# A change to a kernel

A Trainium2 kernel in raw Bass. Each change is traced through the code before it is run; then its result is given, and at the end why.

## The inputs

The reference program's inputs, by name, type and shape:

~~~text
x: float32 [2048, 256]
adj: float32 [2048, 2048]
L0_gnn_weight: float32 [256, 256]
L2_gnn_Wq: float32 [256, 256]
L2_gnn_bq: float32 [256]
L2_gnn_Wk: float32 [256, 256]
L2_gnn_bk: float32 [256]
L2_gnn_Wv: float32 [256, 256]
L2_gnn_bv: float32 [256]
L3_gnn_Wks: float32 [8, 256, 64]
L3_gnn_Wqs: float32 [8, 256, 64]
L3_gnn_Wvs: float32 [8, 256, 64]
L3_gnn_Wo: float32 [8, 64, 256]
~~~

## The kernel

This version passes the check below. Parts that the changes do not touch are left out, as marked.

~~~python
import concourse.bass as bass
from concourse import mybir
from contextlib import ExitStack
F32 = mybir.dt.float32
F32R = mybir.dt.float32r
I32 = mybir.dt.int32
ALU = mybir.AluOpType
ACT = mybir.ActivationFunctionType
AX = mybir.AxisListType
P = 128
N = 2048
D = 256
TILES = N // P
DC = D // P
BLK = 512
CHUNKS = N // BLK
SUB = BLK // P
HELD = 4
HEADS = 8
KD = 64
HK = HEADS * KD
LN_EPS = 1e-5
EDGE_EPS = 1e-12
ATT_SCALE = float(D) ** -0.5
HEAD_SCALE = float(KD) ** -0.5
IDENTITY_BIAS = 0.01
MASK_VAL = 1e16
LOWEST = -3.0e38
Z_LAG = 3
FLAG_STEPS = 10
NORMS_BOUND = (1e8 / (D * HEAD_SCALE)) ** 2
def active(t, lag, count=TILES):
    return not isinstance(t, int) or lag <= t < count + lag
def wait(eng, sem, value):
    if not isinstance(value, int) or value > 0:
        eng.wait_ge(sem, value)
def own_instruction(eng, held):
    eng.sem_inc(held, 1)
def over_tiles(eng, step, lag=0, count=TILES, peel=2, slots=2, tail=0):
    for t in range(peel):
        step(t, t % slots)
    with eng.Fori(peel // slots, (count - tail) // slots) as group:
        for s in range(slots):
            step(group * slots + s, s)
    for t in range(count - tail, count + lag):
        step(t, t % slots)
def loaded(t, s, slots=2):
    return (t - s) * (16 // slots) + 16
def tile_cols(t):
    return bass.ds(t * P, P)
def f32(ap):
    return ap.bitcast(F32)
def build(nc, x, xT, adj, adjT, adj_diag, w0, wqT, bq, wkT, bk, wvT, bv, hwk, hwq, hwv, hwvT, hwo, hwo_rows,
          ident_in, out):
    with ExitStack() as ctx:
        def sb(name, shape, dt=F32):
            return ctx.enter_context(nc.sbuf_tensor(name, shape, dt))
        def sem(name):
            return ctx.enter_context(nc.semaphore(name))
        X = sb("X", [P, TILES, D])
        XT = sb("XT", [P, DC, N])
        opA_hi = sb("opA_hi", [P, TILES, D], F32R)
        opA_lo = sb("opA_lo", [P, TILES, D], F32R)
        with nc.sbuf_tensor("opB_hi", [P, TILES, D], F32R) as opB_hi, \
                nc.sbuf_tensor("opB_lo", [P, TILES, D], F32R) as opB_lo, \
                nc.sbuf_tensor("edges", [P, CHUNKS, BLK], F32R) as edges:
            pass
        X2 = sb("X2", [P, TILES, D])
        incidences = sb("incidences", [P, 2, N])
        heads = sb("heads", [P, N])
        keyT_hi = sb("keyT_hi", [P, DC, N], F32R)
        keyT_lo = sb("keyT_lo", [P, DC, N], F32R)
        raw = sb("raw", [P, 2, N])
        part_hi = sb("part_hi", [P, CHUNKS, BLK], F32R)
        part_lo = sb("part_lo", [P, CHUNKS, BLK], F32R)
        w0_sb = sb("w0_sb", [P, DC, D])
        wqT_sb = sb("wqT_sb", [P, DC, D])
        wkT_sb = sb("wkT_sb", [P, DC, D])
        wvT_sb = sb("wvT_sb", [P, DC, D])
        bq_sb = sb("bq_sb", [P, DC])
        bk_sb = sb("bk_sb", [P, DC])
        bv_sb = sb("bv_sb", [P, D])
        stage = sb("stage", [P, 2, HK * D // P])
        wvo_sb = sb("wvo_sb", [P, DC, D])
        ident = sb("ident", [P, P])
        ident_r = sb("ident_r", [P, P], F32R)
        ones = sb("ones", [P, P])
        ones_r = sb("ones_r", [P, 1], F32R)
# ... lines 89 to 115 left out
        xT_tile = sb("xT_tile", [P, 2, DC, P])
# ... lines 117 to 131 left out
        psum = ctx.enter_context(nc.psum_tensor("psum", [P, 8, BLK], F32))
# ... lines 133 to 142 left out
        held_columns = bank[0][:, 0:2]
        edges_flat = edges[:, :, :].rearrange("p q n -> p (q n)")
        xw_out = [bank[(v + 2) % 4][:, 0:D] for v in range(4)]
        wvo_out = [bank[3][:, c * D:(c + 1) * D] for c in range(DC)]
        totals = bank[2][0:1, 0:4]
        acc_weighted = [wide[:, s, 0:D] for s in range(2)]
        rc_out = [wide[:, 2 + s, 0:P] for s in range(2)]
        inc = [incidences[:, k, :] for k in range(2)]
        HALF = N // 2
        xT_out1 = bank[0][:, 0:D].rearrange("p (c q) -> p c q", c=DC)
        key_out = bank[1][:, 0:D].rearrange("p (c q) -> p c q", c=DC)
        value_out = bank[2][:, 0:D]
        q_out = bank[3][:, 0:D].rearrange("p (c q) -> p c q", c=DC)
        xT_out2 = bank[3][:, D:2 * D].rearrange("p (c q) -> p c q", c=DC)
        attended = bank[2][:, 0:D]
        mixed = bank[2][:, D:2 * D]
        mixed_last = wide[:, 0, 0:D]
        def mixed_of(u):
            return mixed_last if isinstance(u, int) and u >= TILES - 3 else mixed
        ident_in_sem, x_in = sem("ident_in"), [sem(f"x_in{k}") for k in range(2)]
        xT_in, w_in, stage_vo_in, stage_qk_in = (sem(n) for n in ("xT_in", "w_in", "stage_vo_in", "stage_qk_in"))
        row_in = [sem(f"row_in{s}") for s in range(4)]
        row_summed, row_counted = sem("row_summed"), sem("row_counted")
        held_lo_done, held_summed, held_row, held_column, held_taken = (
            sem(n) for n in ("held_lo", "held_summed", "held_row", "held_column", "held_taken"))
        dve_held, pe_held = sem("dve_held"), sem("pe_held")
        consts, ones_ready, ident_ready = sem("consts"), sem("ones_ready"), sem("ident_ready")
        xw_done, wvo_ps, wvo_ready = sem("xw_done"), sem("wvo_ps"), sem("wvo_ready")
        norms_done, degree_step, flag_step = sem("norms_done"), sem("degree_step"), sem("flag_step")
        deg1_done, dinv_done, rcount_done = sem("deg1_done"), sem("dinv_done"), sem("rcount_done")
        z_hi, z_lo, totals_done = sem("z_hi"), sem("z_lo"), sem("totals_done")
        def named(prefix, names):
            return {n: sem(f"{prefix}_{n}") for n in names.split()}
        L0 = named("l0", "in0 in1 hi lo chunk_used acc branch y stats mv veps rstd xn")
        L1 = named("l1", "in0 in1 rc_diag rc_ps heads inc acc y stats mv veps rstd xn rows "
                         "signs xT_ps xT xT_all key_ps key_hi key_lo value_ps value value_hi value_lo")
        L2 = named("l2", "in0 in1 q_ps qf q_hi q_lo scores masked mx nmax exp tr_ps w_hi w_lo attended "
                         "rsum y stats mv veps rstd xn rows xT_ps xT xT_all mixed "
                         "y3 stats3 mv3 veps3 rstd3 out stored0 stored1")
        G = named("l3", "weights key_ps key_hi key_lo value_ps value_hi value_lo adj_in q_ps qf q_hi q_lo "
                        "scores penalty taken masked mx exp tr_ps w_hi w_lo attended rsum head head_t_ps head_t mixed "
                        "added stats mv veps rstd normed stored0 stored1 zeroed")
        head_wq, head_wk, head_wv = (stage[:, 0, k * DC * KD:(k + 1) * DC * KD].rearrange("p (c k) -> p c k", c=DC)
                                     for k in range(3))
        head_wo = stage[0:KD, 1, 0:D]
        head_key_hi, head_key_lo = keyT_hi[0:KD, 0, :], keyT_lo[0:KD, 0, :]
        head_value_hi, head_value_lo = opA_hi[:, :, 0:KD], opA_lo[:, :, 0:KD]
        head_qf, head_q_hi, head_q_lo = qf[0:KD, 0, :], q_hi[0:KD, 0, :], q_lo[0:KD, 0, :]
        head_key_out = wide[0:KD, :, :]
        head_value_out = [bank[2 + k][:, :].rearrange("p (t k) -> p t k", t=TILES // 2) for k in range(2)]
        head_q_out = bank[3][0:KD, 0:P]
        head_attended = bank[2][:, 0:KD]
        head_padded = vf[:, 0:P]
        head_T_out, head_T = bank[3][:, 0:P], qf[:, 1, :]
        head_mixed = bank[2][:, 0:D]
        scores_sb, adj_sb = raw[:, 0, :], raw[:, 1, :]
        def needed(eng):
            eng.wait_ge(flag_step, FLAG_STEPS)
            return eng.value_load(flag_int[0:1, 0:1], min_val=0, max_val=2 * N * N + 1) >= 1
        def heads_and_tiles(eng, per_head, per_tile):
            with eng.Fori(0, HEADS) as h:
                per_head(h)
                with eng.Fori(0, TILES) as t:
                    per_tile(h * TILES + t, t)
        def operand_tiles(t, s):
            if not isinstance(t, int) or t > HELD + 2:
                return [(t - Z_LAG, (s - Z_LAG) % 4)]
            return [(v, v) for v in {HELD: (0,), HELD + 1: (1,), HELD + 2: (2, 3)}.get(t, ())]
        def next_split(t, s):
            if not isinstance(t, int) or HELD + 2 <= t < TILES:
                return [(t - HELD, s, q) for q in range(CHUNKS)]
            return [(0, 0, q) for q in range(CHUNKS)] if t == 0 else [None] * CHUNKS
        def late_split(t):
            return [(1, 1, q) for q in range(CHUNKS) if t == q + 1] if isinstance(t, int) else []
        def score_order(u):
            return (0, 2, 1, 3) if isinstance(u, int) and u == 0 else range(CHUNKS)
# ... lines 219 to 222 left out
        def _(sp):
            def rows(t, s):
                wait(sp, row_summed, t - 3)
                wait(sp, row_counted, t - 3)
                held = isinstance(t, int) and t < HELD
                sp.dma_start(row_slot[s], (adjT if held else adj)[tile_cols(t), :]).then_inc(row_in[s], 16)
            over_tiles(sp, rows, peel=4, slots=4)
            def blocks0(n, s):
                if isinstance(n, int) and n < 2:
                    sp.wait_ge(row_summed, TILES - 3 + n)
                    sp.wait_ge(row_counted, TILES - 3 + n)
                wait(sp, L0["lo"], (n - 1) * CHUNKS)
                sp.dma_start(raw[:, s, :], adjT[tile_cols(n + HELD), :]).then_inc(L0[f"in{s}"], 16)
                if isinstance(n, int) and n < 2:
                    sp.wait_ge(row_summed, TILES - 1 + n)
                    sp.wait_ge(row_counted, TILES - 1 + n)
                    half = slice(n * TILES // 2, (n + 1) * TILES // 2)
                    sp.dma_start(X[:, half, :], x[:, half, :]).then_inc(x_in[n], 16)
                if isinstance(n, int) and n == 1:
                    for dst, src in later_weights:
                        sp.dma_start(dst, src).then_inc(w_in, 16)
            over_tiles(sp, blocks0, count=TILES - HELD)
            def blocks1(t, s):
                if isinstance(t, int) and t < 2:
                    sp.wait_ge(L0["lo"], (TILES - HELD - 1 + t) * CHUNKS)
                wait(sp, L1["inc"], (t - 1) * 2)
                wait(sp, L1["signs"], t - 1)
                sp.dma_start(raw[:, s, :], adjT[tile_cols(t), :]).then_inc(L1[f"in{s}"], 16)
            over_tiles(sp, blocks1)
            def attention(t, s):
                if active(t, 4):
                    u = t - 4
                    sp.wait_ge(L2["out"], u + 1)
                    sp.dma_start(out[tile_cols(u), :], out_tile[:, s, :]).then_inc(L2[f"stored{s}"], 16)
                if active(t, 0):
                    if isinstance(t, int) and t < 2:
                        sp.wait_ge(L1["inc"], (TILES - 1 + t) * 2)
                        sp.wait_ge(L1["signs"], TILES - 1 + t)
                    wait(sp, L2["tr_ps"], (t - 1) * CHUNKS)
                    sp.dma_start(raw[:, s, :], adj[tile_cols(t), :]).then_inc(L2[f"in{s}"], 16)
            over_tiles(sp, attention, lag=4, peel=4)
            for s in range(2):
                sp.wait_ge(L2[f"stored{s}"], 16 * TILES // 2)
            with sp.If(needed(sp)):
                def weights(h):
                    sp.wait_ge(G["added"], h * TILES + 1)
                    for dst, src in ((head_wq, hwq), (head_wk, hwk), (head_wv, hwv)):
                        sp.dma_start(dst, src.rearrange("p (c h k) -> p c h k", c=DC, h=HEADS)[:, :, h, :])\
                            .then_inc(G["weights"], 16)
                    sp.dma_start(head_wo, hwo_rows[bass.ds(h * KD, KD), :]).then_inc(G["weights"], 16)
                def adjacency(n, t):
                    sp.wait_ge(G["taken"], n + 1)
                    sp.dma_start(adj_sb, adj[tile_cols(t), :]).then_inc(G["adj_in"], 16)
                heads_and_tiles(sp, weights, adjacency)
                with sp.Fori(0, TILES // 2) as pair:
                    for s in range(2):
                        sp.wait_ge(G["normed"], pair * 2 + s + 1)
                        sp.dma_start(out[tile_cols(pair * 2 + s), :], out_tile[:, s, :])\
                            .then_inc(G[f"stored{s}"], 16)
                for s in range(2):
                    sp.wait_ge(G[f"stored{s}"], 16 * TILES // 2 + 16)
        @block.gpsimd
        def _(pool):
            nc.gpsimd.memset(minus_half[:, :], -0.5).then_inc(consts, 1)
            nc.gpsimd.memset(ones[:, :], 1.0).then_inc(consts, 1)
            nc.gpsimd.memset(sums[:, :], 0.0).then_inc(consts, 1)
            nc.gpsimd.memset(ln_eps[:, :], LN_EPS).then_inc(consts, 1)
            nc.gpsimd.memset(below_one[:, :], -(1.0 - 2.0 ** -24)).then_inc(consts, 1)
            pool.wait_ge(consts, 5)
            def degree(t, s):
                one = bass.ds(t, 1)
                if isinstance(t, int) and t < HELD:
                    pool.wait_ge(held_taken, t + 1)
                else:
                    pool.wait_ge(row_summed, t + 1)
                nc.gpsimd.tensor_tensor(deg1[:, one], deg[:, one], ones[:, 0:1], ALU.add).then_inc(deg1_done, 1)
                pool.wait_ge(deg1_done, t + 1)
                nc.gpsimd.tensor_tensor(dinv[:, one], deg1[:, one], minus_half[:, 0:1], ALU.pow)\
                    .then_inc(dinv_done, 1)
            over_tiles(pool, degree, peel=HELD)
            pool.wait_ge(degree_step, 1)
            nc.gpsimd.tensor_tensor(rcount[:, :], count_safe[:, :], minus_half[:, :], ALU.pow)\
                .then_inc(rcount_done, 1)
            def norm_scale(L, t, s):
                pool.wait_ge(L["mv"], t + 1)
                nc.gpsimd.tensor_tensor(veps[:, s, :], mv[:, s, 1:2], ln_eps[:, :], ALU.add).then_inc(L["veps"], 1)
                pool.wait_ge(L["veps"], t + 1)
                nc.gpsimd.tensor_tensor(rstd[:, s, :], veps[:, s, :], minus_half[:, 0:1], ALU.pow)\
                    .then_inc(L["rstd"], 1)
            def keep_rows(L, t, s):
                pool.wait_ge(L["xn"], t + 1)
                nc.gpsimd.tensor_copy((X2 if L is L1 else X)[:, t, :], xn[:, s, :]).then_inc(L["rows"], 1)
            def step0(t, s):
                norm_scale(L0, t, s)
            over_tiles(pool, step0)
            def step1(t, s):
                norm_scale(L1, t, s)
                keep_rows(L1, t, s)
                pool.wait_ge(L1["xT"], t + 1)
                nc.gpsimd.tensor_copy(XT[:, :, tile_cols(t)], xT_tile[:, s, :, :]).then_inc(L1["xT_all"], 1)
            over_tiles(pool, step1)
            def step2(t, s):
                if active(t, 1):
                    u = t - 1
                    pool.wait_ge(L2["mv3"], u + 1)
                    nc.gpsimd.tensor_tensor(veps3[:, :], mv3[:, 1:2], ln_eps[:, :], ALU.add)\
                        .then_inc(L2["veps3"], 1)
                    pool.wait_ge(L2["veps3"], u + 1)
                    nc.gpsimd.tensor_tensor(rstd3[:, :], veps3[:, :], minus_half[:, 0:1], ALU.pow)\
                        .then_inc(L2["rstd3"], 1)
                if active(t, 0):
                    norm_scale(L2, t, s)
                    keep_rows(L2, t, s)
                if active(t, 1):
                    u = t - 1
                    pool.wait_ge(L2["xT"], u + 1)
                    nc.gpsimd.tensor_copy(XT[:, :, tile_cols(u)], xT_tile[:, 1 - s, :, :]).then_inc(L2["xT_all"], 1)
            over_tiles(pool, step2, lag=1)
            with pool.If(needed(pool)):
                with pool.Fori(0, TILES) as t:
                    pool.wait_ge(G["mv"], t + 1)
                    nc.gpsimd.tensor_tensor(veps3[:, :], mv3[:, 1:2], ln_eps[:, :], ALU.add).then_inc(G["veps"], 1)
                    pool.wait_ge(G["veps"], t + 1)
                    nc.gpsimd.tensor_tensor(rstd3[:, :], veps3[:, :], minus_half[:, 0:1], ALU.pow)\
                        .then_inc(G["rstd"], 1)
        @block.scalar
        def _(act):
# ... lines 350 to 356 left out
            def degree(t, s):
                if isinstance(t, int) and t < HELD:
                    act.wait_ge(row_in[s], loaded(t, s, 4))
                    nc.scalar.activation(held_hi[t], row_slot[s], ACT.Copy).then_inc(row_summed, 1)
                elif active(t, 0):
                    act.wait_ge(row_in[s], loaded(t, s, 4))
                    wait(act, row_summed, t)
                    nc.scalar.activation(sign_out[:, :], row_slot[s], ACT.Copy,
# ... lines 365 to 376 left out
            def head_diagonal(t, s):
                wait(act, L1["rc_ps"], t - 1)
                nc.scalar.activation(diag_rc[:, s, :], ident[:, :], ACT.Copy, scale=rcount[:, bass.ds(t, 1)])\
                    .then_inc(L1["rc_diag"], 1)
            over_tiles(act, degree, lag=Z_LAG, peel=8, slots=4)
            act.wait_ge(row_summed, TILES)
            def weight_norms():
                act.wait_ge(L1["signs"], 4)
                act.wait_ge(stage_qk_in, 32)
                for s in range(2):
                    wait(act, norms_done, s)
                    nc.scalar.activation(sign_out[:, 0:HK * DC], stage[:, s, :], ACT.Square,
                                         accum_out=sums[:, 1 + s:2 + s]).then_inc(norms_done, 1)
                act.wait_ge(norms_done, 2)
            def split_hi(L, t, s, q):
                if q == 0:
                    act.wait_ge(L[f"in{s}"], loaded(t, s))
                wait(act, L["chunk_used"], (t - 1) * CHUNKS + q + 1)
                nc.scalar.activation(part_hi[:, q, :], raw[:, s, q * BLK:(q + 1) * BLK], ACT.Copy)\
                    .then_inc(L["hi"], 1)
            def step0(t, s):
                if isinstance(t, int) and t == HELD:
                    act.wait_ge(rcount_done, 1)
                    for k in range(2):
                        head_diagonal(k, k)
                for chunk in next_split(t, s):
                    if chunk:
                        split_hi(L0, *chunk)
                if isinstance(t, int) and 1 <= t <= HELD:
                    u = t - 1
                    act.wait_ge(L0["acc"], u + 1)
                    wait(act, L0["y"], u)
                    nc.scalar.activation(branch[:, :], held_acc[u], ACT.Relu, scale=dinv[:, u:u + 1])\
                        .then_inc(L0["branch"], 1)
                for chunk in late_split(t):
                    split_hi(L0, *chunk)
                if isinstance(t, int) and t == 1:
                    act.wait_ge(wvo_ready, DC)
                    for k, src in ((0, hwq), (1, hwk)):
                        act.dma_start(stage[:, k, :], src).then_inc(stage_qk_in, 16)
            over_tiles(act, step0, lag=2, peel=HELD + 2)
            act.wait_ge(w_in, 16 * len(later_weights))
            def queries_hi(t):
                act.wait_ge(L2["qf"], DC * (t + 1))
                wait(act, L2["scores"], t * CHUNKS)
                nc.scalar.activation(q_hi[:, :, :], qf[:, :, :], ACT.Copy).then_inc(L2["q_hi"], 1)
            def step1(t, s):
                for q in range(CHUNKS):
                    if q == 1 and isinstance(t, int) and t == TILES + 1:
                        queries_hi(0)
                    if q == 0 and active(t, 3):
                        w = t - 3
                        act.wait_ge(L1["xT_ps"], w + 1)
                        wait(act, L1["value_ps"], w - 1)
                        wait(act, L1["xT_all"], w - 1)
                        nc.scalar.activation(xT_tile[:, 1 - s, :, :], xT_out1, ACT.Copy).then_inc(L1["xT"], 1)
                    if q == 1 and active(t, 0):
                        act.wait_ge(L1[f"in{s}"], loaded(t, s))
                        wait(act, L1["signs"], t)
                        nc.scalar.activation(sign_out[:, :], raw[:, s, :], ACT.Sign, bias=below_one[:, :],
                                             accum_out=signs[:, bass.ds(t, 1)]).then_inc(L1["signs"], 1)
                    if q == 1 and active(t, 0, TILES - 2):
                        head_diagonal(t + 2, s)
                    if q == 2 and active(t, 3):
                        w = t - 3
                        act.wait_ge(L1["key_ps"], w + 1)
                        for c in range(DC):
                            nc.scalar.activation(keyT_hi[:, c, tile_cols(w)], key_out[:, c, :], ACT.Identity,
                                                 bias=bk_sb[:, c:c + 1]).then_inc(L1["key_hi"], 1)
                        act.wait_ge(L1["value"], w + 1)
                        nc.scalar.activation(opA_hi[:, w, :], vf[:, :], ACT.Copy).then_inc(L1["value_hi"], 1)
                if isinstance(t, int) and t == 3:
                    weight_norms()
            over_tiles(act, step1, lag=3, peel=4, tail=2)
            def weights_hi(u, q):
                act.wait_ge(L2["tr_ps"], u * CHUNKS + q + 1)
                wait(act, L2["attended"], (u - 1) * CHUNKS + q + 1)
                nc.scalar.activation(part_hi[:, q, :], bank[q % 2][:, :], ACT.Copy).then_inc(L2["w_hi"], 1)
            def step2(t, s):
                if active(t, 2):
                    weights_hi(t - 2, 0)
                    weights_hi(t - 2, 1)
                if isinstance(t, int) and t == 1:
                    queries_hi(1)
                if active(t, 1):
                    u = t - 1
                    act.wait_ge(L2["nmax"], u + 1)
                    wait(act, L2["rsum"], u - 1)
                    nc.scalar.activation(raw[:, 1 - s, :], raw[:, 1 - s, :], ACT.Exp, bias=nmax[:, 1 - s, :],
                                         accum_out=wsum[:, 1 - s, :]).then_inc(L2["exp"], 1)
                if active(t, 0) and not (isinstance(t, int) and t < 2):
                    queries_hi(t)
                if active(t, 2):
                    weights_hi(t - 2, 2)
                if active(t, 3):
                    u = t - 3
                    act.wait_ge(L2["xT_ps"], u + 1)
                    wait(act, L2["mixed"], u - 1)
                    wait(act, L2["xT_all"], u - 1)
                    act.wait_ge(L2["qf"], DC * (t + 1) if active(t, 0) else DC * TILES)
                    nc.scalar.activation(xT_tile[:, 1 - s, :, :], xT_out2, ACT.Copy).then_inc(L2["xT"], 1)
                if active(t, 2):
                    weights_hi(t - 2, 3)
            over_tiles(act, step2, lag=3, peel=4)
            with act.If(needed(act)):
                def head_operands(h):
                    act.wait_ge(G["key_ps"], h + 1)
                    nc.scalar.activation(head_key_hi, head_key_out, ACT.Copy).then_inc(G["key_hi"], 1)
                    act.wait_ge(G["value_ps"], h + 1)
                    for k in range(2):
                        nc.scalar.activation(head_value_hi[:, k * TILES // 2:(k + 1) * TILES // 2, :],
                                             head_value_out[k], ACT.Copy).then_inc(G["value_hi"], 1)
# ... lines 489 to 501 left out
        def _(dve):
            def held_to_row(r):
                dve.wait_ge(held_summed, r + 1)
                nc.vector.tensor_reduce(out=held_rows, in_=held_rows_out.rearrange("p w (k i) -> p w i k", i=P),
                                        axis=AX.X, op=ALU.add).then_inc(held_row, 1)
            def held_to_columns(r):
                dve.wait_ge(held_column, r + 1)
                nc.vector.tensor_copy(deg_count[:, :, r], held_columns).then_inc(held_taken, 1)
            def degree(t, s):
# ... lines 511 to 517 left out
                elif active(t, 0):
                    dve.wait_ge(row_in[s], loaded(t, s, 4))
                    wait(dve, row_counted, t)
                    nc.vector.tensor_scalar(part_lo[:, :, :].rearrange("p q n -> p (q n)"), row_slot[s], 0.0, 0.0,
# ... lines 522 to 534 left out
            nc.vector.tensor_scalar(count_safe[:, :], count[:, :], EDGE_EPS ** 2, None, ALU.max)\
                .then_inc(degree_step, 1)
            def split_lo(L, t, s, q):
                dve.wait_ge(L["hi"], t * CHUNKS + q + 1)
                nc.vector.tensor_tensor(part_lo[:, q, :], raw[:, s, q * BLK:(q + 1) * BLK], f32(part_hi[:, q, :]),
                                        ALU.subtract).then_inc(L["lo"], 1)
            def statistics(L, u, b):
                dve.wait_ge(L["y"], u + 1)
                nc.vector.bn_stats(stats[:, b, :], ysum[:, b, :]).then_inc(L["stats"], 1)
                dve.wait_ge(L["stats"], u + 1)
                wait(dve, L["rstd"], u - 1)
                own_instruction(dve, dve_held)
                nc.vector.bn_aggr(mv[:, b, :], stats[:, b, :]).then_inc(L["mv"], 1)
            def norm(L, u, b):
                dve.wait_ge(L["rstd"], u + 1)
                if L is not L0:
                    wait(dve, L["rows"], u - 1)
                normed = X[:, u, :] if L is L0 else xn[:, b, :]
                nc.vector.tensor_scalar(normed, ysum[:, b, :], mv[:, b, 0:1], rstd[:, b, :],
                                        ALU.subtract, ALU.mult).then_inc(L["xn"], 1)
            def incidence(t, s, k):
                cols = slice(k * HALF, (k + 1) * HALF)
                part = raw[:, s, cols]
                if k == 0:
                    dve.wait_ge(L1[f"in{s}"], loaded(t, s))
                    dve.wait_ge(L1["rc_ps"], t + 1)
                nc.vector.scalar_tensor_tensor(
                    heads[:, cols].rearrange("p (j i) -> p j i", i=P), part.rearrange("p (j i) -> p j i", i=P), 0.0,
                    rc_out[s].rearrange("p (o i) -> p o i", o=1).broadcast_to([P, HALF // P, P]),
                    ALU.is_gt, ALU.mult).then_inc(L1["heads"], 1)
                dve.wait_ge(L1["heads"], t * 2 + k + 1)
                nc.vector.tensor_tensor(inc[s][:, cols], part, heads[:, cols], ALU.add).then_inc(L1["inc"], 1)
            def step0(t, s):
                for q, chunk in enumerate(next_split(t, s)):
                    if chunk:
                        split_lo(L0, *chunk)
                    if q == 1 and active(t, 2):
                        norm(L0, t - 2, s)
                if isinstance(t, int) and t == TILES:
                    incidence(0, 0, 0)
                if active(t, 1):
                    b, u = 1 - s, t - 1
                    if not (isinstance(u, int) and u < HELD):
                        dve.wait_ge(L0["acc"], u + 1)
                        wait(dve, L0["y"], u)
                        nc.vector.tensor_scalar(branch[:, :], acc_weighted[b], dinv[:, bass.ds(u, 1)], 0.0,
                                                ALU.mult, ALU.max).then_inc(L0["branch"], 1)
                    if isinstance(t, int) and t == 1:
                        dve.wait_ge(x_in[0], 16)
                    if isinstance(t, int) and t == HELD + 1:
                        dve.wait_ge(x_in[1], 16)
                    dve.wait_ge(L0["branch"], u + 1)
                    nc.vector.tensor_tensor(ysum[:, b, :], branch[:, :], X[:, u, :], ALU.add).then_inc(L0["y"], 1)
                    statistics(L0, u, b)
                for chunk in late_split(t):
                    split_lo(L0, *chunk)
                if isinstance(t, int) and t == TILES:
                    incidence(0, 0, 1)
            over_tiles(dve, step0, lag=2, peel=HELD + 2)
            dve.wait_ge(rcount_done, 1)
            nc.vector.tensor_tensor(head_sum[:, :], count[:, :], rcount[:, :], ALU.mult).then_inc(degree_step, 1)
            dve.wait_ge(degree_step, 2)
            nc.vector.tensor_tensor(edge_deg[:, :], head_sum[:, :], deg[:, :], ALU.add).then_inc(degree_step, 1)
            dve.wait_ge(degree_step, 3)
            nc.vector.reciprocal(redge[:, :], edge_deg[:, :]).then_inc(degree_step, 1)
            dve.wait_ge(w_in, 16 * len(later_weights))
            def full_edges():
                dve.wait_ge(L1["signs"], TILES)
                nc.vector.tensor_scalar(diag_sign[:, :], diag[:, :], 1.0 - 2.0 ** -24, None, ALU.is_gt)\
                    .then_inc(flag_step, 1)
                nc.vector.tensor_scalar(diag_least[:, :], diag[:, :], 1.0 - 2.0 ** -24, None, ALU.is_ge)\
                    .then_inc(flag_step, 1)
                dve.wait_ge(flag_step, 2)
                nc.vector.tensor_tensor(diag_sign[:, :], diag_sign[:, :], diag_least[:, :], ALU.add)\
                    .then_inc(flag_step, 1)
                dve.wait_ge(flag_step, 3)
                nc.vector.tensor_tensor(signs[:, :], signs[:, :], diag_sign[:, :], ALU.subtract).then_inc(flag_step, 1)
                dve.wait_ge(flag_step, 4)
                nc.vector.tensor_scalar(signs[:, :], signs[:, :], float(N), None, ALU.add).then_inc(flag_step, 1)
                dve.wait_ge(flag_step, 5)
                nc.vector.reduce_sum(sums[:, 0:1], signs[:, :], axis=AX.X).then_inc(flag_step, 1)
            def mask_scores(u, b, n, q):
                dve.wait_ge(L2["scores"], u * CHUNKS + n + 1)
                own_instruction(dve, dve_held)
                part = raw[:, b, q * BLK:(q + 1) * BLK]
                nc.vector.tensor_tensor_reduce(out=part, in0=wide[:, q, :], in1=part, scale=2.0,
                                               scalar=LOWEST, op0=ALU.add, op1=ALU.max,
                                               accum_out=mx[:, q:q + 1]).then_inc(L2["masked"], 1)
            def queries(t):
                dve.wait_ge(L2["q_ps"], t + 1)
                wait(dve, L2["q_hi"], t)
                wait(dve, L2["q_lo"], t)
                for c in range(DC):
                    nc.vector.tensor_scalar(qf[:, c, :], q_out[:, c, :], bq_sb[:, c:c + 1], ATT_SCALE / 2,
                                            ALU.add, ALU.mult).then_inc(L2["qf"], 1)
            def queries_lo(t):
                dve.wait_ge(L2["q_hi"], t + 1)
                nc.vector.tensor_tensor(q_lo[:, :, :], qf[:, :, :], f32(q_hi[:, :, :]), ALU.subtract)\
                    .then_inc(L2["q_lo"], 1)
            def step1(t, s):
                if isinstance(t, int) and t == TILES + 1:
                    queries(0)
                for q in range(CHUNKS):
                    if q % 2 == 1 and active(t, 0) and not (isinstance(t, int) and t == 0):
                        incidence(t, s, q // 2)
                    if q == 1 and isinstance(t, int) and t == TILES + 1:
                        queries_lo(0)
                        full_edges()
                    if q == 1 and isinstance(t, int) and t == TILES + 2:
                        dve.wait_ge(L2["in0"], 16)
                        for n, chunk in enumerate(score_order(0)[:3]):
                            mask_scores(0, 0, n, chunk)
                        queries(1)
                    if q == 0 and active(t, 2):
                        wait(dve, L1["xT_ps"], t - 3)
                        norm(L1, t - 2, s)
                    if q == 2 and active(t, 3):
                        w = t - 3
                        dve.wait_ge(L1["value_ps"], w + 1)
                        wait(dve, L1["value_hi"], w)
                        wait(dve, L1["value_lo"], w)
                        nc.vector.tensor_tensor(vf[:, :], value_out, bv_sb[:, :], ALU.add).then_inc(L1["value"], 1)
                        dve.wait_ge(L1["key_hi"], DC * w + DC)
                        for c in range(DC):
                            nc.vector.scalar_tensor_tensor(keyT_lo[:, c, tile_cols(w)], key_out[:, c, :],
                                                           bk_sb[:, c:c + 1], f32(keyT_hi[:, c, tile_cols(w)]),
                                                           ALU.add, ALU.subtract).then_inc(L1["key_lo"], 1)
                        dve.wait_ge(L1["value_hi"], w + 1)
                        nc.vector.tensor_tensor(opA_lo[:, w, :], vf[:, :], f32(opA_hi[:, w, :]), ALU.subtract)\
                            .then_inc(L1["value_lo"], 1)
                if active(t, 1):
                    b, u = 1 - s, t - 1
                    dve.wait_ge(L1["acc"], u + 1)
                    nc.vector.scalar_tensor_tensor(ysum[:, b, :], acc_weighted[b], redge[:, bass.ds(u, 1)],
                                                   X[:, u, :], ALU.mult, ALU.add).then_inc(L1["y"], 1)
                    statistics(L1, u, b)
            over_tiles(dve, step1, lag=3, peel=4)
# ... lines 672 to 683 left out
            def weights_lo(u, q):
                dve.wait_ge(L2["w_hi"], u * CHUNKS + q + 1)
                nc.vector.tensor_tensor(part_lo[:, q, :], bank[q % 2][:, :], f32(part_hi[:, q, :]),
                                        ALU.subtract).then_inc(L2["w_lo"], 1)
            def step2(t, s):
                if isinstance(t, int) and t == 2:
                    needs_general_path()
                def layer3_sum(u):
                    dve.wait_ge(L2["mixed"], u + 1)
                    nc.vector.tensor_tensor(y3[:, :], mixed_of(u), xn[:, s, :], ALU.add).then_inc(L2["y3"], 1)
                    dve.wait_ge(L2["y3"], u + 1)
                    nc.vector.bn_stats(stats3[:, :], y3[:, :]).then_inc(L2["stats3"], 1)
                    dve.wait_ge(L2["stats3"], u + 1)
                    own_instruction(dve, dve_held)
                    nc.vector.bn_aggr(mv3[:, :], stats3[:, :]).then_inc(L2["mv3"], 1)
                def layer2_sum(u, b):
                    dve.wait_ge(L2["attended"], (u + 1) * CHUNKS)
                    dve.wait_ge(L2["exp"], u + 1)
                    nc.vector.reciprocal(rsum[:, :], wsum[:, b, :]).then_inc(L2["rsum"], 1)
                    dve.wait_ge(L2["rsum"], u + 1)
                    nc.vector.scalar_tensor_tensor(ysum[:, b, :], attended, rsum[:, :], X2[:, u, :],
                                                   ALU.mult, ALU.add).then_inc(L2["y"], 1)
                last_weights = isinstance(t, int) and t == TILES + 1
                if active(t, 4) and not last_weights:
# ... lines 708 to 723 left out
                if active(t, 1):
                    b, u = 1 - s, t - 1
                    dve.wait_ge(L2[f"in{b}"], loaded(u, b))
                    wait(dve, L2["mx"], u)
                    for n, q in enumerate(score_order(u)):
# ... lines 729 to 752 left out
            with dve.If(needed(dve)):
                dve.wait_ge(L2["out"], TILES)
                dve.wait_ge(L2["xT_all"], TILES)
                dve.wait_ge(L2["stored0"], 16 * TILES // 2)
                dve.wait_ge(L2["stored1"], 16 * TILES // 2)
# ... lines 758 to 760 left out
                dve.wait_ge(G["taken"], 1)
                nc.vector.memset(mx[:, :], 0.0).then_inc(G["added"], 1)
                def head_operands(h):
                    dve.wait_ge(G["key_hi"], h + 1)
# ... lines 765 to 772 left out
                def tile(n, t):
# ... lines 774 to 780 left out
                    dve.wait_ge(G["penalty"], 2 * n + 1)
                    nc.vector.tensor_scalar(adj_sb, adj_sb, -1.0, 1.0, ALU.mult, ALU.add).then_inc(G["penalty"], 1)
                    dve.wait_ge(G["scores"], n + 1)
                    dve.wait_ge(G["penalty"], 2 * n + 2)
                    nc.vector.scalar_tensor_tensor(scores_sb, adj_sb, -MASK_VAL,
                                                   wide[:, :, :].rearrange("p q n -> p (q n)"),
                                                   ALU.mult, ALU.add).then_inc(G["taken"], 1)
                    dve.wait_ge(G["taken"], n + 2)
                    on_diagonal = scores_sb[:, tile_cols(t)]
                    nc.vector.scalar_tensor_tensor(on_diagonal, ident[:, :], IDENTITY_BIAS, on_diagonal,
                                                   ALU.mult, ALU.add).then_inc(G["masked"], 1)
                    dve.wait_ge(G["masked"], n + 1)
                    nc.vector.reduce_max(nmax[:, 1, :], scores_sb, axis=AX.X).then_inc(G["mx"], 1)
# ... lines 794 to 805 left out
                    dve.wait_ge(G["mixed"], n + 1)
                    nc.vector.tensor_tensor(X[:, t, :], X[:, t, :], head_mixed, ALU.add).then_inc(G["added"], 1)
                heads_and_tiles(dve, head_operands, tile)
                dve.wait_ge(G["added"], HEADS * TILES + 1)
                for s in range(2):
                    dve.sem_inc(G[f"stored{s}"], 16)
# ... lines 812 to 823 left out
        def _(pe):
# ... lines 825 to 837 left out
            def held_turn(r):
                pe.wait_ge(held_row, r + 1)
                for w in range(2):
                    last = nc.tensor.matmul(held_columns[:, w:w + 1], held_rows[:, w, :], ones[0:1, 0:1],
                                            start=True, stop=True)
                last.then_inc(held_column, 1)
# ... lines 844 to 883 left out
                    last = nc.tensor.matmul(held_acc[r], lo, opA_hi[:, v, :], start=False, stop=v == TILES - 1)
                    if v == TILES - 1:
                        last.then_inc(L0["acc"], 1)
            def weighted_sum(t, s, q):
                pe.wait_ge(L0["lo"], t * CHUNKS + q + 1)
                for k in range(SUB):
                    j = q * SUB + k
                    hi, lo = (part[:, q, k * P:(k + 1) * P] for part in (part_hi, part_lo))
                    nc.tensor.matmul(acc_weighted[s], hi, opA_hi[:, j, :], start=j == 0, stop=False)
                    nc.tensor.matmul(acc_weighted[s], hi, opA_lo[:, j, :], start=False, stop=False)
                    last = nc.tensor.matmul(acc_weighted[s], lo, opA_hi[:, j, :], start=False, stop=False)
                last.then_inc(L0["chunk_used"], 1)
            def head_columns(t, s):
                pe.wait_ge(L1["rc_diag"], t + 1)
                wait(pe, L1["heads"], (t - 1) * 2)
                nc.tensor.matmul(rc_out[s], ones[:, :], diag_rc[:, s, :], start=True, stop=True)\
                    .then_inc(L1["rc_ps"], 1)
            def incidence_sum(t, s, q):
                if q % 2 == 0:
                    pe.wait_ge(L1["inc"], t * 2 + q // 2 + 1)
                for k in range(SUB):
                    j = q * SUB + k
                    last = nc.tensor.matmul(acc_weighted[s], inc[s][:, j * P:(j + 1) * P], X[:, j, :],
                                            start=j == 0, stop=j == TILES - 1)
                if q == CHUNKS - 1:
                    last.then_inc(L1["acc"], 1)
            def step0(t, s):
                if isinstance(t, int) and t < HELD:
                    return
                pe.wait_ge(L0["branch"], t - HELD + 1 if isinstance(t, int) and t < HELD + 2 else t - 1)
                for q in range(CHUNKS):
                    weighted_sum(t - HELD, s, q)
                nc.tensor.matmul(acc_weighted[s], ident_r[:, :], opA_hi[:, t, :], start=False, stop=False)
                nc.tensor.matmul(acc_weighted[s], ident_r[:, :], opA_lo[:, t, :], start=False, stop=True)\
                    .then_inc(L0["acc"], 1)
                if isinstance(t, int) and t == HELD + 1:
                    for k in range(2):
                        head_columns(k, k)
            over_tiles(pe, step0, peel=HELD + 2)
            pe.wait_ge(w_in, 16 * len(later_weights))
            def queries(t):
                wait(pe, L2["qf"], DC * t)
                if active(t, 4):
                    pe.wait_ge(L2["xT"], t - 3)
                for o in range(DC):
                    for c in range(DC):
                        last = nc.tensor.matmul(q_out[:, o, :], wqT_sb[:, c, o * P:(o + 1) * P],
                                                XT[:, c, tile_cols(t)], start=c == 0, stop=c == DC - 1)
                last.then_inc(L2["q_ps"], 1)
            def scores(u, q):
                for c in range(DC):
                    keys = slice(q * BLK, (q + 1) * BLK)
                    nc.tensor.matmul(wide[:, q, :], q_hi[:, c, :], keyT_hi[:, c, keys], start=c == 0, stop=False)
                    nc.tensor.matmul(wide[:, q, :], q_hi[:, c, :], keyT_lo[:, c, keys], start=False, stop=False)
                    last = nc.tensor.matmul(wide[:, q, :], q_lo[:, c, :], keyT_hi[:, c, keys],
                                            start=False, stop=c == DC - 1)
                last.then_inc(L2["scores"], 1)
            def step1(t, s):
                if isinstance(t, int) and t == TILES + 1:
                    pe.wait_ge(L2["q_lo"], 1)
                    pe.wait_ge(L1["y"], TILES - 1)
                    pe.wait_ge(L1["key_lo"], DC * (TILES - 4))
                    scores(0, 0)
                    scores(0, 2)
                for q in range(CHUNKS):
                    if q == 1 and isinstance(t, int) and t == TILES:
                        pe.wait_ge(L1["xT_all"], 1)
                        queries(0)
                    if q == 1 and isinstance(t, int) and t == TILES + 1:
                        pe.wait_ge(L1["y"], TILES)
                        scores(0, 1)
                        pe.wait_ge(L1["xT_all"], 2)
                        queries(1)
                    if active(t, 0):
                        if q == 0:
                            if isinstance(t, int) and t < 2:
                                pe.wait_ge(L0["branch"], TILES - 1 + t)
                            wait(pe, L1["y"], t - 1)
                        if isinstance(t, int) and t == 0:
                            pe.wait_ge(L0["xn"], (q + 1) * SUB)
                        incidence_sum(t, s, q)
                        if q == CHUNKS - 1 and active(t, 0, TILES - 2):
                            head_columns(t + 2, s)
                    if q == 0 and active(t, 2):
                        v = t - 2
                        pe.wait_ge(L1["xn"], v + 1)
                        wait(pe, L1["xT"], v)
                        for c in range(DC):
                            last = nc.tensor.transpose(xT_out1[:, c, :], xn[:, s, c * P:(c + 1) * P], ident[:, :])
                        last.then_inc(L1["xT_ps"], 1)
                    if q == 2 and active(t, 2):
                        v = t - 2
                        pe.wait_ge(L1["xT"], v + 1)
                        wait(pe, L1["key_lo"], DC * v)
                        wait(pe, L1["value"], v)
                        for o in range(DC):
                            for c in range(DC):
                                last = nc.tensor.matmul(key_out[:, o, :], wkT_sb[:, c, o * P:(o + 1) * P],
                                                        xT_tile[:, s, c, :], start=c == 0, stop=c == DC - 1)
                        last.then_inc(L1["key_ps"], 1)
                        for c in range(DC):
                            last = nc.tensor.matmul(value_out, xT_tile[:, s, c, :], wvT_sb[:, c, :],
                                                    start=c == 0, stop=c == DC - 1)
                        last.then_inc(L1["value_ps"], 1)
# ... lines 988 to 990 left out
            pe.wait_ge(L1["value_lo"], TILES)
            pe.wait_ge(L1["xT_all"], TILES)
            def step2(t, s):
                if isinstance(t, int) and t == 2:
# ... lines 995 to 1006 left out
                def transpose_weights(q):
                    if q == 0:
                        pe.wait_ge(L2["exp"], v + 1)
                    wait(pe, L2["w_lo"], v * CHUNKS + q - 1)
                    for k in range(SUB):
                        j = q * SUB + k
                        last = nc.tensor.transpose(bank[q % 2][:, k * P:(k + 1) * P],
                                                   raw[:, s, j * P:(j + 1) * P], ident[:, :])
                    last.then_inc(L2["tr_ps"], 1)
# ... lines 1016 to 1032 left out
                def transpose_rows(u):
                    pe.wait_ge(L2["xn"], u + 1)
                    wait(pe, L2["xT"], u)
                    pe.wait_ge(L2["qf"], DC * t if active(t, 0) else DC * TILES)
                    for c in range(DC):
                        last = nc.tensor.transpose(xT_out2[:, c, :], xn[:, 1 - s, c * P:(c + 1) * P], ident[:, :])
                    last.then_inc(L2["xT_ps"], 1)
                def mix(u):
                    pe.wait_ge(L2["xT"], u + 1)
                    wait(pe, L2["y3"], u)
                    if mixed_of(u) is mixed:
# ... lines 1044 to 1072 left out
            with pe.If(needed(pe)):
                def head_operands(h):
                    pe.wait_ge(G["added"], h * TILES + 1)
                    pe.wait_ge(G["weights"], h * 64 + 64)
                    for q in range(CHUNKS):
# ... lines 1078 to 1089 left out
                def tile(n, t):
                    pe.wait_ge(G["added"], n + 1)
                    for c in range(DC):
                        last = nc.tensor.matmul(head_q_out, head_wq[:, c, :], XT[:, c, tile_cols(t)],
# ... lines 1094 to 1127 left out
def kernel(x, adj, L0_gnn_weight, L2_gnn_Wq, L2_gnn_bq, L2_gnn_Wk, L2_gnn_bk, L2_gnn_Wv, L2_gnn_bv,
# ... lines 1129 to 1133 left out
    def chunked(w):
        w = np.asarray(w)
        return w.reshape(-1, P, w.shape[1]).transpose(1, 0, 2)
    def heads_side_by_side(w):
        return np.asarray(w).transpose(1, 0, 2).reshape(D, HK)
    arrays = dict(
        x=x.reshape(TILES, P, D).transpose(1, 0, 2),
        xT=chunked(x.T),
# ... lines 1142 to 1158 left out
    args = {name: nc.dram_tensor(f"{name}_dram", a.shape, mybir.dt.from_np(a.dtype), kind="ExternalInput").ap()
            for name, a in arrays.items()}
    out = nc.dram_tensor("out_dram", (N, D), F32, kind="ExternalOutput").ap()
# ... lines 1162 to 1165 left out
~~~

## The check

Each version is built for the chip and then run in the instruction-level simulator with its race detector on. The run must end, and the outputs must be finite and agree with the reference within bounds. A version can fail by a data race, a semaphore race, a deadlock, NaN or inf, wrong values, a read of memory that it has not written, or a refusal by the build. The simulator fills memory that was never written with NaN and refuses most reads of bytes that still belong to an earlier tile. The race detector takes semaphore waits and drains, with what follows from them, as order. Queue order serves between TensorE's matmuls and transposes, except in the row-tile case below; on another engine it does not order a compute instruction's write after an earlier compute instruction's read, whatever the distance. It also counts as data races, when nothing orders them, two engines on one PSUM bank and 32-partition quadrant, reads included; two matmuls from different row tiles of one tiling mode into one bank and quadrant; and two Pool instructions in which different Q7 cores both read or both write the same 16 partitions, the cores being counted from each operand's start partition. A wait on an engine's compute instruction covers its earlier compute instructions. Most reads of SBUF or PSUM bytes last written under another tensor's name are refused, padding included.

## Change 1, to the kernel above

~~~diff
--- before.py
+++ after.py
@@ -67,7 +67,6 @@
             pass
         X2 = sb("X2", [P, TILES, D])
         incidences = sb("incidences", [P, 2, N])
-        heads = sb("heads", [P, N])
         keyT_hi = sb("keyT_hi", [P, DC, N], F32R)
         keyT_lo = sb("keyT_lo", [P, DC, N], F32R)
         raw = sb("raw", [P, 2, N])
@@ -245,7 +244,7 @@
             def blocks1(t, s):
                 if isinstance(t, int) and t < 2:
                     sp.wait_ge(L0["lo"], (TILES - HELD - 1 + t) * CHUNKS)
-                wait(sp, L1["inc"], (t - 1) * 2)
+                wait(sp, L1["inc"], (t - 1) * 32)
                 wait(sp, L1["signs"], t - 1)
                 sp.dma_start(raw[:, s, :], adjT[tile_cols(t), :]).then_inc(L1[f"in{s}"], 16)
             over_tiles(sp, blocks1)
@@ -256,7 +255,7 @@
                     sp.dma_start(out[tile_cols(u), :], out_tile[:, s, :]).then_inc(L2[f"stored{s}"], 16)
                 if active(t, 0):
                     if isinstance(t, int) and t < 2:
-                        sp.wait_ge(L1["inc"], (TILES - 1 + t) * 2)
+                        sp.wait_ge(L1["inc"], (TILES - 1 + t) * 32)
                         sp.wait_ge(L1["signs"], TILES - 1 + t)
                     wait(sp, L2["tr_ps"], (t - 1) * CHUNKS)
                     sp.dma_start(raw[:, s, :], adj[tile_cols(t), :]).then_inc(L2[f"in{s}"], 16)
@@ -312,15 +311,28 @@
             def keep_rows(L, t, s):
                 pool.wait_ge(L["xn"], t + 1)
                 nc.gpsimd.tensor_copy((X2 if L is L1 else X)[:, t, :], xn[:, s, :]).then_inc(L["rows"], 1)
+            def add_weights(t, s):
+                for k in range(2):
+                    cols = slice(k * HALF, (k + 1) * HALF)
+                    pool.wait_ge(L1["heads"], t * 2 + k + 1)
+                    pool.dma_start(inc[s][:, cols], raw[:, s, cols], accum_op=ALU.add).then_inc(L1["inc"], 16)
             def step0(t, s):
+                if isinstance(t, int) and t == TILES - 1:
+                    add_weights(0, 0)
                 norm_scale(L0, t, s)
-            over_tiles(pool, step0)
+            over_tiles(pool, step0, tail=2)
             def step1(t, s):
-                norm_scale(L1, t, s)
-                keep_rows(L1, t, s)
-                pool.wait_ge(L1["xT"], t + 1)
-                nc.gpsimd.tensor_copy(XT[:, :, tile_cols(t)], xT_tile[:, s, :, :]).then_inc(L1["xT_all"], 1)
-            over_tiles(pool, step1)
+                if active(t, 2):
+                    keep_rows(L1, t - 2, s)
+                if active(t, 3):
+                    u = t - 3
+                    pool.wait_ge(L1["xT"], u + 1)
+                    nc.gpsimd.tensor_copy(XT[:, :, tile_cols(u)], xT_tile[:, 1 - s, :, :]).then_inc(L1["xT_all"], 1)
+                if active(t, 0) and not (isinstance(t, int) and t == 0):
+                    add_weights(t, s)
+                if active(t, 1):
+                    norm_scale(L1, t - 1, 1 - s)
+            over_tiles(pool, step1, lag=3, peel=4)
             def step2(t, s):
                 if active(t, 1):
                     u = t - 1
@@ -559,11 +571,9 @@
                     dve.wait_ge(L1[f"in{s}"], loaded(t, s))
                     dve.wait_ge(L1["rc_ps"], t + 1)
                 nc.vector.scalar_tensor_tensor(
-                    heads[:, cols].rearrange("p (j i) -> p j i", i=P), part.rearrange("p (j i) -> p j i", i=P), 0.0,
+                    inc[s][:, cols].rearrange("p (j i) -> p j i", i=P), part.rearrange("p (j i) -> p j i", i=P), 0.0,
                     rc_out[s].rearrange("p (o i) -> p o i", o=1).broadcast_to([P, HALF // P, P]),
                     ALU.is_gt, ALU.mult).then_inc(L1["heads"], 1)
-                dve.wait_ge(L1["heads"], t * 2 + k + 1)
-                nc.vector.tensor_tensor(inc[s][:, cols], part, heads[:, cols], ALU.add).then_inc(L1["inc"], 1)
             def step0(t, s):
                 for q, chunk in enumerate(next_split(t, s)):
                     if chunk:
@@ -900,7 +910,7 @@
                     .then_inc(L1["rc_ps"], 1)
             def incidence_sum(t, s, q):
                 if q % 2 == 0:
-                    pe.wait_ge(L1["inc"], t * 2 + q // 2 + 1)
+                    pe.wait_ge(L1["inc"], t * 32 + (q // 2) * 16 + 16)
                 for k in range(SUB):
                     j = q * SUB + k
                     last = nc.tensor.matmul(acc_weighted[s], inc[s][:, j * P:(j + 1) * P], X[:, j, :],
~~~

### Trace

1. The hunks in order.
- `heads` (8 KiB per partition) goes, so `keyT_hi` and every later tensor move down.
- `blocks1` and `attention` on SP count `L1["inc"]` in 32s per tile instead of 2s.
- Pool gains `add_weights`: two accumulating DMAs `raw[:, s, cols]` into `inc[s][:, cols]`, each `.then_inc(L1["inc"], 16)`.
- Pool `step0` calls it at t == 15, with `tail=2`. Pool `step1` is skewed: rows at t-2, `xT` at t-3, add at t, norm at t-1, with lag 3 and peel 4.
- DVE `incidence` writes the head product straight into `inc[s]`, and the add is removed.
- PE `incidence_sum` waits `t * 32 + (q // 2) * 16 + 16`.

2. Space and aliasing. The freed `opB_hi` (16 KiB), `opB_lo` (16 KiB) and `edges` (8 KiB) were overlaid by `X2`, `incidences` and `heads`, if allocation follows declaration order. Does `keyT_hi` over `edges` collide? `keyT_hi` is first written by ACT in `step1` after `L1["key_ps"]`, and that lies behind the whole of layer 0, which needs the degrees. Printed waits such as `act.wait_ge(row_summed, TILES)` come before it. The PE lines that read `edges` are left out, but PE reaches the L1 key matmul after them in its own queue. Space only shrinks.

3. Operand legality. The DMA accumulates fp32 to fp32, SBUF to SBUF, and is issued from Pool. The Trainium skill's DMA page ties accumulate to SWDGE, so the engine is right. Each operand is 128 partitions by 1024 contiguous floats. The base bytes in `inc[s]` are written by `scalar_tensor_tensor` under the same name, and `pool.wait_ge(L1["heads"], t * 2 + k + 1)` orders that first. For t=0 the thresholds are 1 and 2; for t=7 they are 15 and 16; for t=15 they are 31 and 32. The value is heads + part, the same sum as before.

4. Could DVE overwrite `inc[s]` while PE still reads tile t-2? At t=7, DVE finished step 6 with `dve.wait_ge(L1["acc"], u + 1)` for u=5, so acc >= 6 and tile 5's matmuls on slot 1 are done. `incidence(7, 1, 0)` follows. That closes for PE.

5. Does the `step0` placement deadlock? Pool at t=15 waits heads 1 and 2. DVE at t=16 runs `norm(L0, 14, s)`, needing rstd >= 15, which Pool issued at t=14. `incidence(0,0,0)` then needs in0 and rc_ps 1, which PE produces at t=5. DVE next forms y and `statistics(L0, 15)`, which needs rstd >= 15, already met. `incidence(0,0,1)` gives heads 2. Pool then runs `norm_scale(L0, 15)`, and DVE's norm of tile 15 at t=17 can go. No cycle.

6. Does the skewed `step1` deadlock? Take t=7.
- Pool `keep_rows(5)` needs xn 6, from DVE step 7 q0, which needs rstd 6, from Pool step 6.
- The `xT` copy for tile 4 needs ACT step 7 q0, fed by PE step 6 q0.
- `add_weights(7)` needs heads 16, from DVE step 7 q3, after its q2 work on tile 4, which PE step 6 and ACT step 7 supply. ACT q1 needs in1 for tile 7, and SP issues that after inc >= 192, that is, tiles through 5, from Pool step 5.
- `norm_scale(6)` needs mv 7, from DVE step 7's end, which needs acc 7, from PE step 6, fed by Pool step 6.
The start is t=1, with `norm_scale(0)`. The end is t=16 `norm_scale(15)`, t=17 `keep_rows(15)`, t=18 `xT` for tile 15. All are supplied.

7. Slot reuse under the skew. `keep_rows` for tile t-2 reads `xn[:, s]`, and t-2 has the parity of t. DVE's next write there waits `L["rows"], u - 1`, which covers tile u-2. `xT_tile[:, 1 - s]` holds t-3, the right parity, and ACT waits `L1["xT_all"], w - 1` before reuse. `norm_scale(L, t - 1, 1 - s)` is also matched. These close.

8. Completion counting on `L1["inc"]`. Previously each +1 came from DVE in order. Now tile 0 has DMA A (half 0) and DMA B (half 1), both adding 16 to one semaphore. Pool issues A after heads 1 and B after heads 2. Is B held until A has landed? The only wait between them is `pool.wait_ge(L1["heads"], t * 2 + k + 1)`. Heads 2 comes from DVE's `incidence(0,0,1)`, and DVE nowhere waits on `L1["inc"]` for tile 0 in between. So A and B can be in flight together.

9. PE waits inc >= 16 for q=0 at t=0. The skill's DMA page says the increment of 16 is one +1 from each of up to 16 engines finishing independently, and warns that two DMAs in flight on one semaphore let a `16·(k+1)` wait pass before the first has landed. Here 10 from A and 6 from B meet 16 while part of half 0 still lacks its accumulate. PE then reads `inc[0][:, 0:128]` while A may still write it. Same at t=7: threshold 240 after 224, with two DMAs eligible. The q=2 wait, `t * 32 + 32`, wants both of its own tile.

10. Does the mix cross tiles too? Pool step 15 waits heads 31. DVE reaches it after acc 14 (tile 13) only, so tile 14's adds may still be outstanding. SP's wait for 480 before overwriting `raw` slot 0, and PE's q=2 wait for tile 14 at 480, can then be met partly by tile 15's increments. That is the same fault again.

11. Contrast with the other multi-DMA semaphores. `w_in` is waited for only at `16 * len(later_weights)`, `stage_qk_in` at 32, and `G["weights"]` at `h * 64 + 64`, each the full total outstanding. `row_in`, `in0` and `in1` are split by slot. The half-way threshold on `L1["inc"]` is of a different kind.

12. Weighing. No deadlock, build refusal or uninitialised read is found. The wait at 16 for tile 0 is met by increments of two unordered DMAs, whatever the later timing. The race on `inc[0]` follows from that same fault, but the semaphore is where it is met first. The forecast is a semaphore race on `L1["inc"]`. What remains open is whether the detector takes same-queue Pool DMAs as completing in order; the Trainium skill says they do not.

Verdict before the run: it fails with a semaphore race (chance of passing: 10 in 100).

### Result

The version read memory that it had not written, or went out of bounds.

~~~text
RuntimeError: Attempt to read data for sbuf tensor keyT_hi (id: 15) accessed memory that's potentially conflicting with
  - edges (line 66, 
~~~

## Trying a fix

The message refuses a read of `keyT_hi` (id 15) because its bytes conflict with `edges`, line 66; the rest is cut. After the `with` block frees 16 + 16 + 8 KiB, `X2` and `incidences` refill 32 KiB. Deleting `heads` drops `keyT_hi[:, 0, :]` onto the 8 KiB of `edges`. The left-out `held_hi`, filled by ACT in `degree`, is likely laid over `keyT_hi`, so that is live during the degrees, contrary to step 2. A repair can keep 8 KiB between `incidences` and `keyT_hi`: the deleted declaration is the fault, and other tensors' early uses are unprinted. Separately, steps 8 to 10 hold: two DMAs mix increments on `L1["inc"]`. A Pool wait for all earlier increments before each DMA mends all its waits.

~~~diff
--- before.py
+++ after.py
@@ -68,4 +68,5 @@
         X2 = sb("X2", [P, TILES, D])
         incidences = sb("incidences", [P, 2, N])
+        heads = sb("heads", [P, N])
         keyT_hi = sb("keyT_hi", [P, DC, N], F32R)
         keyT_lo = sb("keyT_lo", [P, DC, N], F32R)
@@ -315,4 +316,5 @@
                 for k in range(2):
                     cols = slice(k * HALF, (k + 1) * HALF)
+                    wait(pool, L1["inc"], t * 32 + k * 16)
                     pool.wait_ge(L1["heads"], t * 2 + k + 1)
                     pool.dma_start(inc[s][:, cols], raw[:, s, cols], accum_op=ALU.add).then_inc(L1["inc"], 16)
~~~

Every later tensor returns to its passing address, and the total is that of the passing kernel. Each accumulate is issued only after all earlier ones have landed, so 16, 32 and every later threshold name one set of increments. The new wait depends only on DMAs already issued, so it closes no cycle. The remaining risk is an order that DVE's removed waits on `L1["heads"]` supplied to left-out lines; printed reuse is covered by `acc`, `y` and `rstd`. Chance of passing: 80 in 100.

The patched version failed with a data race.

~~~text
RaceCondition: Single-core race (core 0)
READ(redge) without proper synchronization with prior op WRITE(redge) which is DVE instruction #174, but this READ is only synchronized with DVE instructions through #173.
Prior Instruction I-1791 : DVE Reciprocal wait:S[degree_step]>=3 out=[dt.float32@redge_set:[[16, 128], [1, 16]]] in=[dt.float32@edge_deg_set:[[16, 128], [1, 16]]]  update:S[degree_step]++1
Current Instruction I-1798 : DVE TensorScalarPtr wait:S[l1_acc]>=1 out=[dt.float32@ysum_set:[[512, 128], [1, 256]]] in=[dt.float32@psum_set:[[4096, 128], [1, 256]], dt.float32@redge_set:[[16, 128], [1, 1]], dt.float32@X_set:[[4096, 128], [1, 256]]] op0=AluOpType.mult reverse0=False op1=AluOpType.add reverse1=False apply_transpose=False is_tensor_scalar_addr=False is_scalar_tensor_tensor=True is_tensor_tensor_scan=False negate_second_output=False  update:S[l1_y]++1
~~~

### A second try, on top of the first

The run shows the first fault gone: `keyT_hi` is no longer refused, and another fault that it hid now shows. The current instruction, I-1798, is the `L1["y"]` sum for tile 0 and reads `redge`. Its writer, I-1791, is DVE instruction #174, while order reaches only #173. Both are DVE instructions. I-1798 waits `L1["acc"]` >= 1, whose chain leads back to `norm(L0, 15)`, ahead of the reciprocal. In the passing kernel `incidence(1, 1, 0)` came in between with `dve.wait_ge(L1["heads"], t * 2 + k + 1)` on its own later instruction, which covered #174. Change 1 deleted that wait. The repair can supply a wait for the reciprocal itself: it makes the fourth `degree_step` increment, so 4 fits, once, ahead of all readers.

~~~diff
--- before.py
+++ after.py
@@ -610,4 +610,5 @@
             dve.wait_ge(degree_step, 3)
             nc.vector.reciprocal(redge[:, :], edge_deg[:, :]).then_inc(degree_step, 1)
+            dve.wait_ge(degree_step, 4)
             dve.wait_ge(w_in, 16 * len(later_weights))
             def full_edges():
~~~

The printed chain raises `degree_step` to 1, 2, 3 and 4, so the wait can be met and covers every tile's read of `redge`. It depends only on the DVE instruction before it, so no deadlock arises. Other printed DVE reuse is ordered: `ysum` through `acc`, `vf` through `value_hi` and `value_lo`, `mv` through `rstd` and `stats`. The remaining risk is a left-out DVE line that leaned on the removed `heads` waits. Chance of passing: 84 in 100.

The patched version passed the check.

The pass confirms both patches together; the `L1["inc"]` wait was never tested without the others, and the patched version was not run on a chip. The last line cures the `redge` race, which sat in printed lines, not left-out ones as the first forecast feared. Given up: overlap between accumulates, and `heads` keeps 8 KiB unused. A semaphore per half and slot, not tried here, would mend the counting on `L1["inc"]` as well, but neither of the other two faults. What `held_hi` overlays is a guess.

## Why change 1 failed

The check decides the first fault: most reads of bytes last written under another tensor's name are refused. The full-size `heads` had kept the two names apart. Which read tripped is not known, and whether a chip would read wrong bytes through this overlap is unclear.

The second rule: an engine's queue does not order a read after an earlier write outside TensorE; a wait or a drain must. The deleted wait had supplied it. Whether a chip would have read `redge` stale is open, since the instructions of `incidence(1, 1, 0)` and `incidence(1, 1, 1)` lie between the reciprocal and its first reader.

The trace in hindsight. Step 2 went wrong. It asked "Does `keyT_hi` over `edges` collide?" and closed on time order, from one printed first write. It did not test the name rule, and the left-out lines may use the same bytes earlier. "Space only shrinks" is no defence, since the deletion moved another tensor onto `edges`, a pair that the step had itself named. The sizes 16, 16 and 8 KiB against 16, 16 and 16 KiB showed the new pair beforehand.

No step asked what else the deleted `dve.wait_ge(L1["heads"], t * 2 + k + 1)` had ordered. Step 1 lists only "the add is removed", and step 4 looks at PE's reads alone. The printed reciprocal and its first reader, with no wait reaching it between them, showed the race.

Step 5 has a wrong count: `wait(dve, L["rstd"], u - 1)` with u=15 needs 14, not 15; its conclusion stands. Step 9's remark that the q=2 wait "wants both of its own tile" fails for the reason step 10 gives. Step 12 found no refused read only because it took over step 2's answer, and its forecast names neither of the two faults that the runs reported.

The fault forecast in step 12, two DMAs in flight on `L1["inc"]` with a half-way threshold, stands by the rule quoted in step 9. No run reported it, because the first stopped earlier and both later ones carried its mend. In the patched version Pool issues each accumulate only after the earlier ones have landed.

To carry over. When a tensor is deleted from a stack of allocations laid over freed ones, recompute which later tensor now covers each freed name, and test every read of it against the last-written-name rule, not only against time order. When a wait is deleted, look for every later access, read or write and on any engine, that it also ordered, and check that another wait or drain still orders it.
